# A change to a kernel

A Trainium2 kernel in raw Bass. Each change is traced through the code before it is run; then its result is given, and at the end why.

## The inputs

From the reference program:

~~~python
kernel_name = 'mk_vit_tower_d1_tok_img768_r4_41cbb2'
~~~

The reference program's inputs, by name, type and shape:

~~~text
x: float32 [64, 3, 224, 224]
L0_tok_W: float32 [192, 768]
L0_tok_b: float32 [192]
L0_tok_class_token: float32 [1, 192]
L0_tok_pos_embed: float32 [197, 192]
L0_attn_w_qkv: float32 [192, 576]
L0_attn_w_proj: float32 [192, 192]
L0_attn_b_proj: float32 [192]
L0_ffn_gumbel_weights: float32 [3]
L0_ffn_n1l_g: float32 [192]
L0_ffn_n1l_b: float32 [192]
L0_ffn_n1s_g: float32 [192]
L0_ffn_n1s_b: float32 [192]
L0_ffn_w_qkv: float32 [192, 576]
L0_ffn_w_proj: float32 [192, 192]
L0_ffn_b_proj: float32 [192]
L0_ffn_n2l_g: float32 [192]
L0_ffn_n2l_b: float32 [192]
L0_ffn_n2s_g: float32 [192]
L0_ffn_n2s_b: float32 [192]
L0_ffn_w_fc1: float32 [192, 768]
L0_ffn_b_fc1: float32 [768]
L0_ffn_w_fc2: float32 [768, 192]
L0_ffn_b_fc2: float32 [192]
~~~

## The kernel

This version passes the check below. Parts that the changes do not touch are left out, as marked.

~~~python
import concourse.bass as bass
from concourse import mybir
from contextlib import ExitStack
import numpy as np
B, NTOK, D = 64, 197, 192
HEADS, HD = 12, 16
HID = 4 * D
NP, PS, CH, IMG = 14, 16, 3, 224
T = 99
TI = 2 * T
TP = 2 * TI
PAIRS = B // 2
LARGE = PAIRS // 2
HC = HID // 128
NPASS = 5
KEEP_CH = [D, D // 2, D // 3]
KEEP_HEADS = [HEADS, HEADS // 2, HEADS // 3]
IMW = 2 * PS + IMG * NP
EPS = 1e-5
HT_SLOTS = 9
def attention(x):
    steps = []
    for k in range(12):
        steps.append((x, "score", k))
        if k >= 2 and k % 2 == 0:
            steps.append((x, "pv", k // 2 - 1))
# ... lines 27 to 36 stand in the diff
    out, j = [], 0
    for i, s in enumerate(a):
        out.append(s)
        while j < len(b) and (j + 1) * len(a) <= (i + 1) * len(b):
            out.append(b[j])
            j += 1
    return out + b[j:]
def mlp(branches):
    steps = []
    for n in range(branches):
# ... lines 47 to 70 stand in the diff
    x, what, n = step
    if what == "tok":
        return {"tok_made": 1, f"bank_read{turn}": 1}
    if what in ("xT", "v", "back", "proj", "mrow", "fc1", "fc2"):
# ... lines 75 to 86 left out
    if what in SCORE_STEPS:
# ... lines 88 to 90 left out
    if what == "norm":
        s = {"stats_ready": 2, "var_ready": 1, "rstd_ready": 1, "xn_ready": 1}
# ... lines 93 to 117 stand in the diff
            if what == "ot":
                self.turn[step] = self.turn[(x, "pv", 2 * n)]
# ... lines 120 to 131 left out
        self.per = so_far
        self.end = {k: self.start.get(k, 0) + self.count * so_far.get(k, 0) for k in {**start, **so_far}}
    def value(self, name, inside, it):
        base = self.start.get(name, 0) + inside
        per = self.per.get(name, 0)
        if self.count == 1 or per == 0:
            return base
        return (it - self.first) * per + base
# ... lines 140 to 145 stand in the diff
def make_phases():
    phases, start = [], dict(LEAD)
# ... lines 148 to 157 left out
def build(nc, I, out):
# ... lines 159 to 161 left out
    with ExitStack() as ctx:
        def sb(name, shape, dt=f32):
            return ctx.enter_context(nc.sbuf_tensor(name, shape, dt))
# ... lines 165 to 167 left out
        pos = sb("pos", [T, 2, D])
        w_tok = sb("w_tok", [2 * CH * PS, PS // 2, D])
        w_in = {x: sb(f"w_in_{x}", [128, NPASS, 3 * D], f32r) for x in "ab"}
        w_out = {x: sb(f"w_out_{x}", [128, NPASS, D], f32r) for x in "ab"}
# ... lines 172 to 175 left out
        const_out = {x: sb(f"const_out_{x}", [T, D]) for x in "ab"}
        const_fc2 = sb("const_fc2", [T, D])
# ... lines 178 to 186 stand in the diff
        fc1_raw = sb("fc1_raw", [128, HC])
        img = sb("img", [2 * CH * PS, IMW])
        xn = {x: sb(f"xn_{x}", [T, 4, D]) for x in "ab"}
        parts = {x: sb(f"parts_{x}", [128, 4 * 2 * D]) for x in "ab"}
        xT = {x: sb(f"xT_{x}", [128, 3, TP], f32r) for x in "ab"}
        qk_hi = {x: sb(f"qk_hi_{x}", [128, 3, TP]) for x in "ab"}
        q_st = {x: sb(f"q_st_{x}", [128, 6, TP], f32r) for x in "ab"}
        k_st = {x: sb(f"k_st_{x}", [128, 6, TP], f32r) for x in "ab"}
        vt = {x: sb(f"vt_{x}", [T, 4, HEADS, 32]) for x in "ab"}
# ... lines 196 to 201 stand in the diff
        stats = {x: sb(f"stats_{x}", [T, 4, 6]) for x in "ab"}
        mv = {x: sb(f"mv_{x}", [T, 4, 2]) for x in "ab"}
        ve = {x: sb(f"ve_{x}", [T, 2, 4]) for x in "ab"}
        rstd = {x: sb(f"rstd_{x}", [T, 2, 4]) for x in "ab"}
        rden = {x: sb(f"rden_{x}", [T, 4, HEADS]) for x in "ab"}
        carrier = sb("carrier", [1, 1 + len(LEAD)])
        neg_max = sb("neg_max", [T, 4, HEADS])
        max_rows = sb("max_rows", [HEADS, TP], f32r)
        xs = {x: parts[x][0:T, :].rearrange("p (t n) -> p t n", t=4) for x in "ab"}
# ... lines 211 to 216 stand in the diff
        names = sorted({n for p in phases for n in p.end})
        sem = {n: ctx.enter_context(nc.semaphore(n)) for n in names}
# ... lines 219 to 221 left out
        setup_done = ctx.enter_context(nc.semaphore("setup_done"))
        setup_link = ctx.enter_context(nc.semaphore("setup_link"))
        def slots(n):
            return stage[:, 0:3 * n].rearrange("p (s n) -> p s n", s=3)
        def raw(n, s):
# ... lines 227 to 236 stand in the diff
                        (rden["a"][0:2, 0, 0:6], I["tok_rows"][:, D:TI])] + [
                            (k_st["b"][64 * e + 48:64 * e + 49, t, :].bitcast(f32), one_row) for e in range(2) for t in range(6)]
            if task == "in_a":
                return [(slots(3 * D), I["w_in_a"])]
            if task == "in_b":
                return [(slots(3 * D), I["w_in_b"]), (gain[:, :], I[f"n1{set_}_g"]), (shift[:, :], I[f"n1{set_}_b"])]
            if task == "out_a":
# ... lines 244 to 260 stand in the diff
                at_load[k, task], at_task[k, task] = n_load, n_task
        def setup_sync(sp, k):
            for task in TASKS[k]:
                if at_task[k, task] > 1:
                    sp.wait_ge(setup_done, at_task[k, task] - 1)
                for dst, src in loads(k, task):
                    sp.dma_start(dst, src).then_inc(setup_in, 16)
        def setup_tensor(pe, k):
            mm = nc.tensor.matmul
            for task in TASKS[k]:
# ... lines 271 to 278 left out
                if task == "in_b":
                    for c in range(3):
                        mm(bank[:, 1, c:c + 1], raw(576, 0)[:, c * 128:(c + 1) * 128], shift[:, 0:1], start=True, stop=False)
                        mm(bank[:, 1, c:c + 1], raw_hi(576)[:, c * 128:(c + 1) * 128], shift[64:128, 1:2], start=False, stop=True)
                    for c, n in ((0, 128), (1, 64)):
# ... lines 284 to 290 stand in the diff
                if task in ("const_a", "const_b"):
                    last = mm(bank[0:T, 3, 0:D], ones[0:1, 0:T], bout_row[:, :], start=True, stop=task == "const_a")
# ... lines 293 to 295 left out
                if task == "fc1":
                    for n in range(phases[k].branches):
                        low = min(KEEP_CH[n], 128)
                        for m in range(HC):
                            at = bank[:, (0, 2, 3)[n], m:m + 1]
                            last = mm(at, stage[0:low, m * 128:(m + 1) * 128], shift[0:low, 0:1], start=True, stop=low < 128)
                            if low == 128:
# ... lines 303 to 309 stand in the diff
        def vbr(c):
# ... lines 311 to 319 stand in the diff
            def link(ins):
                links[0] += 1
                ins.then_inc(setup_link, 1)
                v.wait_ge(setup_link, links[0])
            def store(w, n):
                link(nc.vector.tensor_copy(w[:, 0:3, :], slots(n)))
                nc.vector.tensor_tensor(w[:, 3, :], raw(n, 0), w[:, 0, :].bitcast(f32), ALU.subtract)
                return nc.vector.tensor_tensor(w[64:128, 4, :], raw_hi(n), w[64:128, 1, :].bitcast(f32), ALU.subtract)
            for task in TASKS[k]:
# ... lines 329 to 337 stand in the diff
                                                   pos[:, :, :], ALU.add)
                if task in ("in_a", "in_b"):
# ... lines 340 to 348 left out
                        link(nc.vector.tensor_scalar(q, q, HD ** -0.5, None, ALU.mult))
                    last = store(w_in[task[-1]], 3 * D)
# ... lines 351 to 357 stand in the diff
                        link(nc.vector.tensor_tensor(b2_row[:, :], bank[0:1, 0, 0:D], b2_row[:, :], ALU.mult))
                    link(nc.vector.memset(stage[:, 3 * D:3 * D + 2 * T], 1.0))
# ... lines 360 to 364 left out
                if task == "fc1":
                    for n in range(phases[k].branches):
                        nc.vector.tensor_tensor(bias_fc1[:, n, :], bank[:, (0, 2, 3)[n], 0:HC], fc1_raw[:, :], ALU.add)
                    for s in range(3):
                        link(nc.vector.tensor_scalar(raw(HID, s), raw(HID, s), gain[:, s:s + 1], None, ALU.mult))
# ... lines 370 to 376 stand in the diff
                        at = 0
                        for n in range(3):
# ... lines 379 to 381 left out
                    last = nc.vector.tensor_copy(const_fc2[:, :], bank[0:T, 1, 0:D])
                last.then_inc(setup_done, 1)
        def tok_rows(v):
            nc.vector.tensor_copy(w_fc2[0:2, 0, 0:D - T], rows[0:2, D + T:2 * D])
# ... lines 386 to 396 stand in the diff
                        n += 3 + 1
                    if task == "in_b":
                        n += 3 + 3 + 1
                    if task == "out_a":
                        n += 1
                    if task == "out_b":
# ... lines 403 to 409 stand in the diff
            return nc.tensor.matmul(dst, lhs, rhs, start=first, stop=last)
        def by_feature(dst, x, w, col, width, n0=0, n=TP):
# ... lines 412 to 420 left out
        def unit(n):
            g, i, hp = n // 4, (n // 2) % 2, n % 2
            return g, i, hp, 2 * g + hp
# ... lines 424 to 430 stand in the diff
                for g in range(2):
                    for c in range(CH):
                        p = (g * CH + c) * PS
                        at = PS - g * (PS // 2)
                        sp.dma_start(img[p:p + PS, at:at + NP * IMG].rearrange("p (py w) -> p py w", w=IMG),
                                     I["x"][b, c].rearrange("(py ph) w -> ph py w", ph=PS)).then_inc(sem["img_in"], 16)
# ... lines 437 to 441 left out
                    sp.wait_ge(sem["pv_done"], v)
# ... lines 443 to 457 left out
        def tensor_step(pe, ph, step, it):
# ... lines 459 to 464 left out
            if what == "tok":
                bank_free()
                pe.wait_ge(sem["img_in"], ph.upto("img_in", ("a", "img", n), it))
                for u in range(2):
                    for j in range(PS // 2):
                        at = u * (T - 1) * PS + u * PS + j
                        ins = tile_mm(bank[0:T, t, u * D:(u + 1) * D], img[:, at:at + (T - 1) * PS + 1:PS],
                                      w_tok[:, j, :], j == 0, j == PS // 2 - 1)
                ins.then_inc(sem["tok_made"], 1)
# ... lines 474 to 480 stand in the diff
                ins.then_inc(sem[f"bank_full{t}"], 1)
            if what in ("qk", "v", "proj", "fc1"):
                bank_free()
                which = {"qk": 0, "v": 0, "proj": 1, "fc1": 2}[what]
                for c in range(3):
                    st = (x, "xT", 3 * which + c)
                    pe.wait_ge(sem[f"bank_read{ph.turn[st]}"], ph.upto(f"bank_read{ph.turn[st]}", st, it))
                if what == "qk":
                    ins = by_feature(bank[:, t, 0:TP], x, w_in[x], n * 128, D)
                if what == "fc1":
                    ins = by_feature(bank[:, t, 0:TP], x, w_fc1, n % HC * 128, KEEP_CH[n // HC])
# ... lines 492 to 495 left out
                ins.then_inc(sem[f"bank_full{t}"], 1)
            if what in SCORE_STEPS:
# ... lines 498 to 500 left out
                pe.wait_ge(sem[f"stack_in_{x}"], ph.upto(f"stack_in_{x}", (x, "stack", 0), it))
# ... lines 502 to 512 left out
                ins.then_inc(sem[f"score_full{t}"], 1)
            if what == "pv":
                g, i = n // 2, n % 2
                if i == 0:
                    bank_free()
                for hp in range(2):
                    st = (x, "score", 2 * n + hp)
                    pe.wait_ge(sem[f"score_read{ph.turn[st]}"], ph.upto(f"score_read{ph.turn[st]}", st, it))
                st = (x, "v", i)
                pe.wait_ge(sem[f"bank_read{ph.turn[st]}"], ph.upto(f"bank_read{ph.turn[st]}", st, it))
                for u in range(2):
                    keys = T - u
                    for hp in range(2):
                        for e in range(2):
# ... lines 527 to 533 stand in the diff
                st = (x, "ot", 2)
                pe.wait_ge(sem[f"bank_read{ph.turn[st]}"], ph.upto(f"bank_read{ph.turn[st]}", st, it))
                for g in range(3):
                    ins = nc.tensor.transpose(bank[0:T, t, g * 128:(g + 1) * 128], oT[x][:, g, n * T:(n + 1) * T], ident[:, :])
                ins.then_inc(sem[f"bank_full{t}"], 1)
            if what == "mrow":
                bank_free()
                for k in (10, 11):
                    st = ("b", "max", k)
                    pe.wait_ge(sem[f"score_read{ph.turn[st]}"], ph.upto(f"score_read{ph.turn[st]}", st, it))
                for tt in range(4):
                    ins = nc.tensor.transpose(bank[0:HEADS, t, tt * T:(tt + 1) * T], neg_max[:, tt, :], ident[0:T, 0:T])
                ins.then_inc(sem[f"bank_full{t}"], 1)
            if what == "fc2":
                bank_free()
                br, i = n // 2, n % 2
                st = ("b", "fc1", br * HC + HC - 1)
                for m in range(HC):
                    st = ("b", "fc1", br * HC + m)
                    pe.wait_ge(sem[f"bank_read{ph.turn[st]}"], ph.upto(f"bank_read{ph.turn[st]}", st, it))
                width, at = KEEP_CH[br], sum(KEEP_CH[:br])
                for u in range(2):
                    tt = 2 * i + u
                    for m in range(HC):
                        ins = tile_mm(bank[0:T, t, u * D:u * D + width], hid[:, (br * HC + m) % HT_SLOTS, tt * T:(tt + 1) * T],
                                      w_fc2[:, m, at:at + width], m == 0, m == HC - 1)
                ins.then_inc(sem[f"bank_full{t}"], 1)
        def full(eng, ph, step, it):
            t = ph.turn[step]
            eng.wait_ge(sem[f"bank_full{t}"], ph.upto(f"bank_full{t}", step, it))
# ... lines 564 to 571 stand in the diff
            if what == "xT" and n % 3 != 1:
                t = full(act, ph, step, it)
                nc.scalar.activation(xT[x][:, n % 3, :], bank[:, t, 0:TP], ACT.Identity).then_inc(sem[f"bank_read{t}"], 1)
# ... lines 575 to 579 left out
            if what == "v":
                t = full(act, ph, step, it)
                nc.scalar.activation(vt[x][:, 2 * n:2 * n + 2, :, 0:HD],
                                     bank[0:T, t, 0:2 * D].rearrange("p (u h d) -> p u h d", u=2, h=HEADS),
                                     ACT.Identity).then_inc(sem[f"bank_read{t}"], 1)
# ... lines 585 to 595 stand in the diff
                nc.scalar.activation(max_rows[:, :], bank[0:HEADS, t, 0:TP], ACT.Identity).then_inc(sem[f"bank_read{t}"], 1)
            if what == "fc1":
                t = full(act, ph, step, it)
                if n >= HT_SLOTS:
                    for i in range(2):
                        st = ("b", "fc2", 2 * ((n - HT_SLOTS) // HC) + i)
                        act.wait_ge(sem[f"bank_full{ph.turn[st]}"], ph.upto(f"bank_full{ph.turn[st]}", st, it))
                nc.scalar.activation(hid[:, n % HT_SLOTS, :], bank[:, t, 0:TP], ACT.Gelu,
                                     bias=bias_fc1[:, n // HC, n % HC:n % HC + 1]).then_inc(sem[f"bank_read{t}"], 1)
            if what == "out":
                for i in range(2):
                    st = ("b", "fc2", 2 * ph.branches - 2 + i)
                    act.wait_ge(sem[f"bank_read{ph.turn[st]}"], ph.upto(f"bank_read{ph.turn[st]}", st, it))
# ... lines 609 to 611 left out
                            .then_inc(sem["out_done"], 16)
        def wait_xn(eng, ph, step, it):
            x, _, n = step
            if n == 1:
                st = (x, "back", 3)
                t = ph.turn[st]
                eng.wait_ge(sem[f"bank_read{t}"], ph.upto(f"bank_read{t}", st, it))
            else:
                eng.wait_ge(sem["xn_ready"], ph.upto("xn_ready", (x, "norm", n // 2), it))
        def pool_step(pool, ph, step, it):
            x, what, n = step
            if what == "norm":
# ... lines 624 to 656 stand in the diff
                src = {("a", 0): h, ("b", 0): h2, ("b", 1): x2}[x, n]
# ... lines 658 to 667 stand in the diff
                    ins = nc.vector.bn_stats(stats[x][:, tt, :], src[:, tt, :])
                ins.then_inc(sem["stats_ready"], 1)
                v.wait_ge(sem["stats_ready"], ph.upto("stats_ready", step, it, 1))
                nc.vector.memset(carrier[:, 0:1], 0.0)
                for tt in range(4):
                    ins = nc.vector.bn_aggr(mv[x][:, tt, :], stats[x][:, tt, :])
                ins.then_inc(sem["stats_ready"], 1)
                v.wait_ge(sem["stats_ready"], ph.upto("stats_ready", step, it, 2))
                var = mv[x][:, :, 1]
                nc.vector.tensor_scalar(ve[x][:, 0, :], var, EPS, None, ALU.add)
# ... lines 678 to 692 stand in the diff
            if what == "qk":
                t = ph.turn[step]
                v.wait_ge(sem["qk_hi_ready"], ph.upto("qk_hi_ready", step, it))
                bias = bias_qk[:, n:n + 1] if x == "b" else 0.0
                nc.vector.scalar_tensor_tensor(qk_lo[x][:, n, :].bitcast(f32r), bank[:, t, 0:TP], bias, qk_hi[x][:, n, :],
                                               ALU.add, ALU.subtract).then_inc(sem[f"bank_read{t}"], 1)
# ... lines 699 to 705 left out
            if what == "ot":
                t = ph.turn[step]
                v.wait_ge(sem["pv_done"], ph.upto("pv_done", (x, "pv", 2 * n + 1), it))
# ... lines 709 to 712 left out
                else:
                    ins = nc.vector.tensor_copy(oT[x][:, n, :], bank[:, t, 0:TP])
# ... lines 715 to 720 stand in the diff
                nc.vector.tensor_tensor(xn[x][:, n, :].rearrange("p (h d) -> p h d", h=HEADS), o[:, :, 0:HD],
                                        rden[x][:, n, :].unsqueeze(2).to_broadcast([T, HEADS, HD]), ALU.mult)\
                    .then_inc(sem[f"bank_read{t}"], 1)
# ... lines 724 to 736 stand in the diff
                    dst, src = x2, y
                nc.vector.tensor_tensor(dst[:, 2 * n:2 * n + 2, :], bank[0:T, t, 0:2 * D].rearrange("p (u n) -> p u n", u=2),
                                        src[:, 2 * n:2 * n + 2, :], ALU.add).then_inc(sem[f"bank_read{t}"], 1)
# ... lines 740 to 752 stand in the diff
                eng.wait_ge(sem[f"bank_read{t}"], ph.upto(f"bank_read{t}", st, it))
        def run(eng, ph, do):
            if ph.count > 1:
                with eng.Fori(ph.first, ph.first + ph.count) as it:
                    for step in ph.steps:
# ... lines 758 to 763 left out
        for k, ph in enumerate(phases):
            with nc.Block() as block:
# ... lines 766 to 772 left out
                def _(pool):
                    if k == 0:
                        nc.gpsimd.memset(neg_half[:, :], -0.5).then_inc(init, 1)
                        nc.gpsimd.memset(vt["a"][:, :, :, :], 1.0).then_inc(init, 1)
                        nc.gpsimd.memset(vt["b"][:, :, :, :], 1.0).then_inc(init, 1)
                        nc.gpsimd.memset(img[:, :], 0.0).then_inc(init, 1)
                        nc.gpsimd.memset(one_row, 1.0).then_inc(init, 1)
                        pool.wait_ge(init, 6)
                    run(pool, ph, pool_step)
                @block.vector
                def _(v):
                    if k == 0:
                        nc.vector.memset(ones[:, :], 1.0).then_inc(init, 1)
                        for at, (name, lead) in enumerate(LEAD.items()):
                            nc.vector.memset(carrier[:, 1 + at:2 + at], 0.0).then_inc(sem[name], lead)
# ... lines 788 to 797 left out
                        act.wait_ge(sem["out_done"], ph.end["out_done"])
# ... lines 799 to 809 left out
    def get(name):
        return np.asarray(inputs[name])
# ... lines 812 to 818 left out
    pos = np.zeros((TI, D), f)
# ... lines 820 to 853 left out
~~~

## The check

Each version is built for the chip and then run in the instruction-level simulator with its race detector on. The run must end, and the outputs must be finite and agree with the reference within bounds. A version can fail by a data race, a semaphore race, a deadlock, NaN or inf, wrong values, a read of memory that it has not written, or a refusal by the build. The simulator fills memory that was never written with NaN and refuses most reads of bytes that still belong to an earlier tile.

## Change 1, to the kernel above

~~~diff
--- before.py
+++ after.py
@@ -27,10 +27,10 @@
             if (k // 2 - 1) % 2 == 1:
                 steps.append((x, "ot", (k // 2 - 1) // 2))
     return steps + [(x, "pv", 5), (x, "ot", 2)]
-def split(x, n):
-    return [(x, "split", n)] + [(x, "xT", 3 * n + c) for c in range(3)]
+def transposes(x, n):
+    return [(x, "xT", 3 * n + c) for c in range(3)]
 def project_in(x):
-    return [(x, "qk", 0), (x, "qk", 1), (x, "qk", 2), (x, "stack", 0), (x, "v", 0), (x, "v", 1)]
+    return transposes(x, 0) + [(x, "qk", c) for c in range(3)] + [(x, "stack", 0), (x, "v", 0), (x, "v", 1)]
 def back(x):
     return [(x, "back", t) for t in range(4)]
 def merge(a, b):
@@ -47,24 +47,37 @@
         steps += [("b", "fc1", n * HC + m) for m in range(HC)]
         steps += [("b", "fc2", 2 * n), ("b", "fc2", 2 * n + 1)]
     return steps
-A_HEAD = [("a", "img", 0), ("a", "tok", 0), ("a", "img", 1)]
-A_IN = [("a", "tok", 1), ("a", "norm", 0)]
-A_OUT = [("a", "proj", 0), ("a", "proj", 1)]
-B_IN = [("b", "norm", 0)] + split("b", 0) + project_in("b")
-B_MAX = [("b", "max", k) for k in range(12)] + [("b", "mrow", 0)]
-B_OUT = [("b", "proj", 0), ("b", "proj", 1), ("b", "norm", 1)]
+def body(branches):
+    att_a, att_b, maxes, fc = attention("a"), attention("b"), [("b", "max", k) for k in range(12)], mlp(branches)
+    def at(att, kind, k):
+        return [s[1:] for s in att].index((kind, k)) + 1
+    a8, b3, b7 = at(att_a, "score", 7), at(att_b, "score", 2), at(att_b, "score", 6)
+    return ([("b", "const", 0)] + project_in("b") + project_in("a") + [("a", "img", 0)]
+            + maxes[:4] + merge(maxes[4:], att_a[:a8]) + [("b", "mrow", 0)] + att_a[a8:]
+            + [("a", "tok", 0), ("a", "img", 1)] + back("a")
+            + att_b[:b3] + [("a", "split", 1)] + att_b[b3:]
+            + back("b") + [("b", "split", 1), ("a", "tok", 1)]
+            + transposes("b", 1) + [("b", "proj", 0), ("b", "proj", 1), ("b", "norm", 1)]
+            + transposes("a", 1) + [("a", "proj", 0), ("a", "proj", 1)]
+            + [("b", "split", 2), ("b", "sum", 0)] + transposes("b", 2) + fc[:2]
+            + [("b", "norm", 0)] + fc[2:4] + [("b", "split", 0)] + fc[4:6]
+            + [("a", "norm", 0), ("a", "split", 0)] + fc[6:] + [("b", "out", 0)])
+A_HEAD = [("a", "img", 0), ("a", "tok", 0), ("a", "img", 1), ("a", "tok", 1), ("a", "norm", 0), ("a", "split", 0)]
+B_NEXT = [("b", "norm", 0), ("b", "split", 0)]
 def order(kind, branches):
-    att_a, att_b = attention("a"), attention("b")
-    tail = split("b", 2) + mlp(branches) + [("b", "out", 0)]
+    if kind == "first":
+        return A_HEAD
+    steps = body(branches)
     if kind == "a":
-        return A_HEAD + A_IN + split("a", 0) + project_in("a") + att_a + back("a") + split("a", 1) + A_OUT
+        return [s for s in steps if s[0] == "a" or s in B_NEXT]
     if kind == "b":
-        return B_IN + B_MAX + att_b + back("b") + split("b", 1) + B_OUT + tail
-    cut = [att_b.index(("b", "ot", g)) + 1 for g in (0, 1)]
-    return (A_HEAD + B_IN + A_IN + split("a", 0) + project_in("a") + B_MAX + att_a
-            + att_b[:cut[0]] + back("a") + att_b[cut[0]:cut[1]] + split("a", 1) + att_b[cut[1]:]
-            + back("b") + split("b", 1) + B_OUT + A_OUT + tail)
-PHASES = [("a", 0, 1, -1), ("ab", 1, LARGE, 0), ("ab", 3, PAIRS - LARGE - 1, LARGE), ("b", 3, 1, PAIRS - 1)]
+        return [s for s in steps if s[0] == "b" and s not in B_NEXT]
+    if kind == "last":
+        return [s for s in steps if s not in A_HEAD]
+    return steps
+PHASES = [("first", 0, 1, -2), ("a", 0, 1, -1), ("ab", 1, LARGE, 0), ("ab", 3, PAIRS - LARGE - 2, LARGE),
+          ("last", 3, 1, PAIRS - 2), ("b", 3, 1, PAIRS - 1)]
+LARGE_PHASE, SMALL = 2, 3
 BANK_STEPS = ("tok", "xT", "qk", "v", "pv", "back", "proj", "mrow", "fc1", "fc2")
 SCORE_STEPS = ("score", "max")
 def signals(step, turn):
@@ -93,25 +106,29 @@
         if (x, n) == ("a", 0):
             s["hb_ready"] = 1
         if (x, n) == ("b", 0):
-            s.update(y_ready=1, yb_ready=1)
-        if (x, n) == ("b", 1):
-            s.update(f_half=1, f_ready=1)
+            s.update(y_ready=1, hc_ready=1)
         return s
     if what == "split":
-        return {"hi_ready": 1, "split_done": 3}
+        return {"hi_ready": 1, f"split_done_{x}": 3}
+    if what == "sum":
+        return {"f_half": 1, "f_ready": 1}
+    if what == "const":
+        return {"yb_ready": 1}
     if what == "stack":
         return {f"stack_in_{x}": 24 * 16}
     if what == "out":
         return {"out_done": 4 * 16}
     raise KeyError(what)
-LEAD = {"out_done": 1, "f_ready": 1}
+LEAD = {"out_done": 1}
 class Phase:
     def __init__(self, spec, start):
         self.kind, self.branches, self.count, self.first = spec
         self.steps = order(self.kind, self.branches)
         self.start = dict(start)
         self.turn, self.before, self.after = {}, {}, {}
-        banks = scores = probs = 0
+        self.pos = {step: i for i, step in enumerate(self.steps)}
+        self.weights = [step for step in self.steps if step[1] == "score"]
+        banks = scores = 0
         so_far = {}
         for step in self.steps:
             x, what, n = step
@@ -140,6 +157,14 @@
     def upto(self, name, step, it, k=None):
         inside = self.after[step].get(name, 0) if k is None else self.before[step].get(name, 0) + k
         return self.value(name, inside, it)
+    def seen(self, name, by, step, it, k=None):
+        if by in self.pos and self.pos[by] < self.pos[step]:
+            return self.upto(name, by, it, k)
+        if self.count == 1:
+            return self.start.get(name) or None
+        inside = self.after[by].get(name, 0) if k is None else self.before[by].get(name, 0) + k
+        assert self.start[name] + inside > self.per[name]
+        return self.value(name, inside - self.per[name], it)
     def ahead(self, name, step, it):
         v = self.value(name, self.before[step].get(name, 0), it)
         return None if isinstance(v, int) and v == 0 else v
@@ -178,9 +203,6 @@
         gain = sb("gain", [128, 3])
         shift = sb("shift", [128, 3])
         v_bias = sb("v_bias", [128, 2])
-        rows = sb("rows", [3, 2 * D])
-        bout_row = sb("bout_row", [1, D])
-        b2_row = sb("b2_row", [1, D])
         gum_row = sb("gum_row", [1, 3])
         gum_col = sb("gum_col", [3, 1])
         gum_all = sb("gum_all", [128, 3])
@@ -196,6 +218,7 @@
         probs = sb("probs", [T, 4, 2, TP])
         h = sb("h", [T, 4, D])
         h2 = sb("h2", [T, 4, D])
+        h2c = sb("h2c", [T, 4, D])
         y = sb("y", [T, 4, D])
         x2 = sb("x2", [T, 4, D])
         hid = sb("hid", [128, HT_SLOTS, TP])
@@ -211,6 +234,9 @@
         qk_lo = {x: parts[x][:, 0:3 * TP].rearrange("p (c n) -> p c n", c=3) for x in "ab"}
         oT = qk_hi
         stage = hid[:, :, :].rearrange("p s n -> p (s n)")
+        rows = hid[0:3, 7, 0:2 * D]
+        bout_row = hid[0:1, 6, 0:D]
+        b2_row = hid[0:1, 6, D:2 * D]
         one_row = hid[0:1, HT_SLOTS - 1, :]
         score_ps = ctx.enter_context(nc.psum_tensor("score_ps", [128, 4, 512], f32))
         bank = ctx.enter_context(nc.psum_tensor("bank", [128, 4, 512], f32))
@@ -227,10 +253,10 @@
             return stage[:, s * n:(s + 1) * n]
         def raw_hi(n):
             return stage[64:128, n:2 * n]
-        TASKS = {0: ["tok", "in_a", "out_a", "const_a"], 1: ["in_b", "out_b", "const_b", "fc1", "fc2"],
-                 2: ["in_b", "out_b", "const_b", "fc1", "fc2"], 3: []}
+        B_TASKS = ["in_b", "out_b", "const_b", "fc1", "fc2"]
+        TASKS = {0: ["tok", "in_a", "out_a", "const_a"], 1: [], 2: B_TASKS, 3: B_TASKS, 4: [], 5: []}
         def loads(k, task):
-            set_ = "l" if k == 1 else "s"
+            set_ = "l" if k == LARGE_PHASE else "s"
             if task == "tok":
                 return [(w_tok[:, :, :], I["w_tok"]), (pos[:, :, :], I["pos"]), (ident[:, :], I["ident"]),
                         (rows[0:2, 0:D], I["cls_b"]), (rows[0:2, D:D + D], I["tok_rows"][:, 0:D]),
@@ -244,17 +270,17 @@
                 return [(slots(D), I["w_out_a"]), (bout_row[:, :], I["b_out_a"])]
             if task == "out_b":
                 more = [(rows[:, 0:D], I["keep_cols"]), (hid[0:3, 3, 0:3 * 128], I["keep_rows"]),
-                        (gum_col[:, :], I["gum_col"])] if k == 2 else []
+                        (gum_col[:, :], I["gum_col"])] if k == SMALL else []
                 return [(slots(D), I["w_out_b"]), (bout_row[:, :], I["b_out_b"]), (b2_row[:, :], I["b_fc2"])] + more
             if task == "fc1":
                 return [(slots(HID), I["w_fc1"]), (gain[:, :], I[f"n2{set_}_g"]), (shift[:, :], I[f"n2{set_}_b"]),
                         (fc1_raw[:, :], I["b_fc1"])]
             if task == "fc2":
                 return [(stage[:, 0:HC * D].rearrange("p (m n) -> p m n", m=HC), I["w_fc2"])] + (
-                    [(gum_row[:, :], I["gum_row"])] if k == 2 else [])
+                    [(gum_row[:, :], I["gum_row"])] if k == SMALL else [])
             return []
         at_load, at_task, n_load, n_task = {}, {}, 0, 0
-        for k in range(4):
+        for k in range(len(PHASES)):
             for task in TASKS[k]:
                 n_load += 16 * len(loads(k, task))
                 n_task += 1
@@ -284,7 +310,7 @@
                         at = 2 * D + c * 128
                         mm(bank[128 - n:128, 2, c:c + 1], raw(576, 0)[:, at:at + n], shift[:, 0:1], start=True, stop=False)
                         last = mm(bank[128 - n:128, 2, c:c + 1], raw_hi(576)[:, at:at + n], shift[64:128, 1:2], start=False, stop=True)
-                if task == "out_b" and k == 2:
+                if task == "out_b" and k == SMALL:
                     pe.wait_ge(setup_link, link_at["cols"])
                     for s in range(3):
                         last = mm(bank[:, s, 0:D], hid[0:3, 3, s * 128:(s + 1) * 128], rows[0:3, 0:D], start=True, stop=True)
@@ -303,7 +329,7 @@
                                 last = mm(at, raw_hi(HID)[:, m * 128:(m + 1) * 128], shift[64:128, 1:2], start=False, stop=True)
                 if task == "fc2":
                     last = mm(bank[0:T, 1, 0:D], ones[0:1, 0:T], b2_row[:, :], start=True, stop=True)
-                    if k == 2:
+                    if k == SMALL:
                         last = mm(bank[:, 0, 0:3], ones[:, :], gum_row[:, :], start=True, stop=True)
                 if last is not None:
                     last.then_inc(setup_sums, 1)
@@ -311,9 +337,9 @@
             return stage[(0, 64)[c]:128, 3 * D + c * T:3 * D + (c + 1) * T]
         HAS_SUMS = {"tok", "in_b", "const_a", "const_b", "fc1", "fc2"}
         at_sums, n_sums = {}, 0
-        for k in range(4):
+        for k in range(len(PHASES)):
             for task in TASKS[k]:
-                n_sums += task in HAS_SUMS or (task == "out_b" and k == 2)
+                n_sums += task in HAS_SUMS or (task == "out_b" and k == SMALL)
                 at_sums[k, task] = n_sums
         link_at = {"cols": None}
         def setup_vector(v, k, links):
@@ -329,9 +355,9 @@
                 v.wait_ge(setup_in, at_load[k, task])
                 if task == "tok":
                     link(tok_rows(v))
-                if task == "out_b" and k == 2:
+                if task == "out_b" and k == SMALL:
                     link(nc.vector.tensor_scalar(rows[:, 0:D], rows[:, 0:D], gum_col[:, 0:1], None, ALU.mult))
-                if task in HAS_SUMS or (task == "out_b" and k == 2):
+                if task in HAS_SUMS or (task == "out_b" and k == SMALL):
                     v.wait_ge(setup_sums, at_sums[k, task])
                 if task == "tok":
                     last = nc.vector.tensor_tensor(pos[:, :, :], bank[0:T, 0, 0:2 * D].rearrange("p (u n) -> p u n", u=2),
@@ -351,7 +377,7 @@
                 if task == "out_a":
                     last = store(w_out["a"], D)
                 if task == "out_b":
-                    if k == 2:
+                    if k == SMALL:
                         for s in range(3):
                             link(nc.vector.tensor_tensor(raw(D, s), bank[:, s, 0:D], raw(D, s), ALU.mult))
                         link(nc.vector.tensor_tensor(bout_row[:, :], bank[0:1, 0, 0:D], bout_row[:, :], ALU.mult))
@@ -370,7 +396,7 @@
                     last = store(w_fc1, HID)
                 if task == "fc2":
                     src = stage[:, 0:HC * D].rearrange("p (m n) -> p m n", m=HC)
-                    if k == 1:
+                    if k == LARGE_PHASE:
                         nc.vector.tensor_copy(w_fc2[:, :, 0:D], src)
                     else:
                         link(nc.vector.tensor_copy(gum_all[:, :], bank[:, 0, 0:3]))
@@ -386,11 +412,11 @@
             return nc.vector.tensor_copy(w_fc2[0:2, 0, D - T:T], rden["a"][0:2, 0, 0:6])
         def count_links():
             n = 0
-            for k in range(4):
+            for k in range(len(PHASES)):
                 for task in TASKS[k]:
                     if task == "tok":
                         n += 1
-                    if task == "out_b" and k == 2:
+                    if task == "out_b" and k == SMALL:
                         link_at["cols"] = n + 1
                         n += 1 + 5
                     if task == "in_a":
@@ -403,7 +429,7 @@
                         n += 1 + 2 + 1
                     if task == "fc1":
                         n += 3 + 1
-                    if task == "fc2" and k == 2:
+                    if task == "fc2" and k == SMALL:
                         n += 1
         count_links()
         def tile_mm(dst, lhs, rhs, first, last):
@@ -424,7 +450,7 @@
         def sync_step(sp, ph, step, it):
             x, what, n = step
             if what == "img":
-                b = n if ph.kind == "a" else sp.snap(2 * (it + 1) + n)
+                b = 2 * (it + 2) + n if ph.count == 1 else sp.snap(2 * (it + 2) + n)
                 made = ph.ahead("tok_made", step, it)
                 if made is not None:
                     sp.wait_ge(sem["tok_made"], made)
@@ -474,7 +500,7 @@
             if what == "xT":
                 bank_free()
                 s = (x, "split", n // 3)
-                pe.wait_ge(sem["split_done"], ph.upto("split_done", s, it))
+                pe.wait_ge(sem[f"split_done_{x}"], ph.seen(f"split_done_{x}", s, step, it))
                 c = n % 3
                 for tt in range(4):
                     ins = nc.tensor.transpose(bank[:, t, tt * T:(tt + 1) * T], xs[x][:, tt, c * 128:(c + 1) * 128], ident[0:T, 0:T])
@@ -527,7 +553,8 @@
                             qd = 2 * hp + e
                             ins = tile_mm(bank[32 * qd:32 * qd + 32, t, i * TI:(i + 1) * TI],
                                           vt[x][0:keys, 2 * i + u, 4 * g + qd, :],
-                                          probs[0:keys, (2 * n + hp) % 4, e, u * TI:(u + 1) * TI], u == 0, u == 1)
+                                          probs[0:keys, ph.weights.index((x, "score", 2 * n + hp)) % 4, e, u * TI:(u + 1) * TI],
+                                          u == 0, u == 1)
                 ins.then_inc(sem["pv_done"], 1)
             if what == "back":
                 bank_free()
@@ -564,8 +591,22 @@
             return t
         def scalar_step(act, ph, step, it):
             x, what, n = step
+            if (x, what, n) == ("b", "norm", 0):
+                for i in range(2):
+                    st = ("a", "proj", i)
+                    act.wait_ge(sem[f"bank_read{ph.turn[st]}"], ph.upto(f"bank_read{ph.turn[st]}", st, it))
+                val = ph.ahead("f_half", step, it)
+                if val is not None:
+                    act.wait_ge(sem["f_half"], val)
+                nc.scalar.activation(h2c[:, :, :], h2[:, :, :], ACT.Identity).then_inc(sem["hc_ready"], 1)
             if what == "split":
                 wait_xn(act, ph, step, it)
+                if n == 1:
+                    act.wait_ge(sem[f"stack_in_{x}"], ph.upto(f"stack_in_{x}", (x, "stack", 0), it))
+                else:
+                    st = (x, "xT", 5 if n == 2 or x == "a" else 8)
+                    if st in ph.pos:
+                        act.wait_ge(sem[f"bank_full{ph.turn[st]}"], ph.upto(f"bank_full{ph.turn[st]}", st, it))
                 nc.scalar.activation(xs[x][:, :, 0:128].bitcast(f32r), xn[x][:, :, 0:128], ACT.Identity)
                 nc.scalar.activation(xs[x][:, :, 192:256].bitcast(f32r), xn[x][:, :, 128:D], ACT.Identity)\
                     .then_inc(sem["hi_ready"], 1)
@@ -585,11 +626,16 @@
             if what == "score":
                 t = ph.turn[step]
                 act.wait_ge(sem[f"score_full{t}"], ph.upto(f"score_full{t}", step, it))
-                v = ph.upto("pv_done", (x, "pv", (n - 4) // 2), it) if n >= 4 else ph.ahead("pv_done", step, it)
+                w = ph.weights.index(step)
+                if w >= 4:
+                    x4, _, n4 = ph.weights[w - 4]
+                    v = ph.upto("pv_done", (x4, "pv", n4 // 2), it)
+                else:
+                    v = ph.ahead("pv_done", step, it)
                 if v is not None:
                     act.wait_ge(sem["pv_done"], v)
                 func, bias = (ACT.Square, 1.0) if x == "a" else (ACT.Exp, 0.0)
-                nc.scalar.activation(probs[:, n % 4, :, :], score_ps[0:T, 2 * t:2 * t + 2, 0:TP], func, bias=bias)\
+                nc.scalar.activation(probs[:, w % 4, :, :], score_ps[0:T, 2 * t:2 * t + 2, 0:TP], func, bias=bias)\
                     .then_inc(sem[f"score_read{t}"], 1)
             if what == "mrow":
                 t = full(act, ph, step, it)
@@ -624,33 +670,40 @@
                 pool.wait_ge(sem["var_ready"], ph.upto("var_ready", step, it))
                 nc.gpsimd.tensor_tensor(rstd[x][:, :, :], ve[x][:, :, :], neg_half[:, :].rearrange("p (a b) -> p a b", a=2),
                                         ALU.pow).then_inc(sem["rstd_ready"], 1)
-                if (x, n) == ("a", 0):
+                if x == "a":
                     pool.wait_ge(sem["xn_ready"], ph.upto("xn_ready", step, it))
-                    nc.gpsimd.tensor_tensor(h[:, :, :], h[:, :, :], const_out["a"][:, :].unsqueeze(1).to_broadcast([T, 4, D]),
+                    val = ph.ahead("hc_ready", step, it)
+                    if val is not None:
+                        pool.wait_ge(sem["hc_ready"], val)
+                    nc.gpsimd.tensor_tensor(h2[:, :, :], h[:, :, :], const_out["a"][:, :].unsqueeze(1).to_broadcast([T, 4, D]),
                                             ALU.add).then_inc(sem["hb_ready"], 1)
-                if (x, n) == ("b", 0):
-                    pool.wait_ge(sem["y_ready"], ph.upto("y_ready", step, it))
-                    nc.gpsimd.tensor_tensor(y[:, :, :], y[:, :, :], const_out["b"][:, :].unsqueeze(1).to_broadcast([T, 4, D]),
-                                            ALU.add).then_inc(sem["yb_ready"], 1)
-                if (x, n) == ("b", 1):
-                    pool.wait_ge(sem["xn_ready"], ph.upto("xn_ready", step, it))
-                    nc.gpsimd.tensor_tensor(x2[:, :, :], x2[:, :, :], h2[:, :, :], ALU.add).then_inc(sem["f_half"], 1)
-                    pool.wait_ge(sem["f_half"], ph.upto("f_half", step, it))
-                    nc.gpsimd.tensor_tensor(x2[:, :, :], x2[:, :, :], const_fc2[:, :].unsqueeze(1).to_broadcast([T, 4, D]),
-                                            ALU.add).then_inc(sem["f_ready"], 1)
+            if what == "const":
+                pool.wait_ge(sem["y_ready"], ph.seen("y_ready", ("b", "norm", 0), step, it))
+                nc.gpsimd.tensor_tensor(y[:, :, :], y[:, :, :], const_out["b"][:, :].unsqueeze(1).to_broadcast([T, 4, D]),
+                                        ALU.add).then_inc(sem["yb_ready"], 1)
+            if what == "sum":
+                pool.wait_ge(sem["xn_ready"], ph.upto("xn_ready", ("b", "norm", 1), it))
+                pool.wait_ge(sem["hc_ready"], ph.seen("hc_ready", ("b", "norm", 0), step, it))
+                nc.gpsimd.tensor_tensor(x2[:, :, :], x2[:, :, :], h2c[:, :, :], ALU.add).then_inc(sem["f_half"], 1)
+                pool.wait_ge(sem["f_half"], ph.upto("f_half", step, it))
+                nc.gpsimd.tensor_tensor(x2[:, :, :], x2[:, :, :], const_fc2[:, :].unsqueeze(1).to_broadcast([T, 4, D]),
+                                        ALU.add).then_inc(sem["f_ready"], 1)
             if what == "split":
                 pool.wait_ge(sem["hi_ready"], ph.upto("hi_ready", step, it))
                 nc.gpsimd.tensor_tensor(xs[x][:, :, 128:192].bitcast(f32r), xn[x][:, :, 0:64], xs[x][:, :, 0:64], ALU.subtract)\
-                    .then_inc(sem["split_done"], 1)
+                    .then_inc(sem[f"split_done_{x}"], 1)
                 nc.gpsimd.tensor_tensor(xs[x][:, :, 256:320].bitcast(f32r), xn[x][:, :, 64:128], xs[x][:, :, 64:128], ALU.subtract)\
-                    .then_inc(sem["split_done"], 1)
+                    .then_inc(sem[f"split_done_{x}"], 1)
                 nc.gpsimd.tensor_tensor(xs[x][:, :, 320:384].bitcast(f32r), xn[x][:, :, 128:D], xs[x][:, :, 192:256], ALU.subtract)\
-                    .then_inc(sem["split_done"], 1)
+                    .then_inc(sem[f"split_done_{x}"], 1)
         def vector_step(v, ph, step, it):
             x, what, n = step
             if what == "tok":
                 t = ph.turn[step]
                 v.wait_ge(sem["tok_made"], ph.upto("tok_made", step, it))
+                val = ph.ahead("hb_ready", step, it)
+                if val is not None:
+                    v.wait_ge(sem["hb_ready"], val)
                 nc.vector.tensor_tensor(h[:, 2 * n:2 * n + 2, :], bank[0:T, t, 0:2 * D].rearrange("p (u n) -> p u n", u=2),
                                         pos[:, :, :], ALU.add).then_inc(sem[f"bank_read{t}"], 1)
             if what == "norm":
@@ -658,10 +711,7 @@
                 if (x, n) == ("a", 0):
                     wait_own(v, ph, [("a", "tok", i) for i in range(2)], it)
                 if (x, n) == ("b", 0):
-                    for s in range(4):
-                        val = ph.ahead(f"bank_read{s}", ph.steps[0], it)
-                        if val is not None:
-                            v.wait_ge(sem[f"bank_read{s}"], val)
+                    wait_own(v, ph, [("a", "proj", i) for i in range(2)], it)
                 if (x, n) == ("b", 1):
                     wait_own(v, ph, [("b", "proj", i) for i in range(2)], it)
                 for tt in range(4):
@@ -678,15 +728,16 @@
                 two = (1.0 + EPS, EPS * EPS) if (x, n) == ("b", 0) else (1.0, EPS)
                 nc.vector.tensor_scalar(ve[x][:, 1, :], var, two[0], two[1], ALU.mult, ALU.add).then_inc(sem["var_ready"], 1)
                 v.wait_ge(sem["rstd_ready"], ph.upto("rstd_ready", step, it))
+                read_xn(v, ph, step, it)
+                for tt in range(4):
+                    ins = nc.vector.tensor_scalar(xn[x][:, tt, :], src[:, tt, :], mv[x][:, tt, 0:1], rstd[x][:, 1, tt:tt + 1],
+                                                  ALU.subtract, ALU.mult)
+                ins.then_inc(sem["xn_ready"], 1)
                 if (x, n) == ("b", 0):
                     for tt in range(4):
                         ins = nc.vector.tensor_scalar(y[:, tt, :], src[:, tt, :], mv[x][:, tt, 0:1], rstd[x][:, 0, tt:tt + 1],
                                                       ALU.subtract, ALU.mult)
                     ins.then_inc(sem["y_ready"], 1)
-                for tt in range(4):
-                    ins = nc.vector.tensor_scalar(xn[x][:, tt, :], src[:, tt, :], mv[x][:, tt, 0:1], rstd[x][:, 1, tt:tt + 1],
-                                                  ALU.subtract, ALU.mult)
-                ins.then_inc(sem["xn_ready"], 1)
             if what == "xT" and n % 3 == 1:
                 t = full(v, ph, step, it)
                 nc.vector.tensor_copy(xT[x][:, 1, :], bank[:, t, 0:TP]).then_inc(sem[f"bank_read{t}"], 1)
@@ -715,6 +766,8 @@
                 ins.then_inc(sem[f"bank_read{t}"], 1)
             if what == "back":
                 t = full(v, ph, step, it)
+                if n == 0:
+                    read_xn(v, ph, step, it)
                 o = bank[0:T, t, 0:3 * 128].rearrange("p (h d) -> p h d", h=HEADS)
                 nc.vector.reciprocal(rden[x][:, n, :], o[:, :, HD]).then_inc(sem["rden_ready"], 1)
                 v.wait_ge(sem["rden_ready"], ph.upto("rden_ready", step, it))
@@ -724,13 +777,10 @@
             if what == "proj":
                 t = full(v, ph, step, it)
                 if x == "a":
-                    v.wait_ge(sem["hb_ready"], ph.upto("hb_ready", ("a", "norm", 0), it))
-                    val = ph.ahead("f_ready", step, it)
-                    if val is not None:
-                        v.wait_ge(sem["f_ready"], val)
-                    dst, src = h2, h
+                    v.wait_ge(sem["hb_ready"], ph.seen("hb_ready", ("a", "norm", 0), step, it))
+                    dst = src = h2
                 else:
-                    v.wait_ge(sem["yb_ready"], ph.upto("yb_ready", ("b", "norm", 0), it))
+                    v.wait_ge(sem["yb_ready"], ph.upto("yb_ready", ("b", "const", 0), it))
                     val = ph.ahead("out_done", step, it)
                     if val is not None:
                         v.wait_ge(sem["out_done"], val)
@@ -740,13 +790,17 @@
             if what == "fc2":
                 t = full(v, ph, step, it)
                 br, i = n // 2, n % 2
-                v.wait_ge(sem["f_ready"], ph.upto("f_ready", ("b", "norm", 1), it))
+                v.wait_ge(sem["f_ready"], ph.upto("f_ready", ("b", "sum", 0), it))
                 if br:
                     wait_own(v, ph, [("b", "fc2", n - 2)], it)
                 w = KEEP_CH[br]
                 acc = x2[:, 2 * i:2 * i + 2, 0:w]
                 nc.vector.tensor_tensor(acc, bank[0:T, t, 0:2 * D].rearrange("p (u n) -> p u n", u=2)[:, :, 0:w],
                                         acc, ALU.add).then_inc(sem[f"bank_read{t}"], 1)
+        def read_xn(eng, ph, step, it):
+            val = ph.ahead(f"split_done_{step[0]}", step, it)
+            if val is not None:
+                eng.wait_ge(sem[f"split_done_{step[0]}"], val)
         def wait_own(eng, ph, steps, it):
             for st in steps:
                 t = ph.turn[st]
~~~

### Trace

1. Hunks in order.
 - `split` becomes `transposes`. `project_in` now begins with the xT steps. `body` and `B_NEXT` are new, `A_HEAD` and `order` are changed, and the phases go from four to six.
 - `signals`: `split_done_a`/`split_done_b`, `hc_ready`, and new steps `sum` and `const`. `LEAD` loses `f_ready`. `Phase` gains `pos`, `weights` and `seen`.
 - SBUF: `rows`, `bout_row` and `b2_row` become views of `hid`; `h2c` is added.
 - Setup: `TASKS` keys and the `SMALL`/`LARGE_PHASE` names.
 - Sync: image index `2 * (it + 2) + n`. Tensor: the xT wait and the probs slot in pv.
 - Scalar: an h2c copy, extra split waits, probs slots by `weights`. Pool: h2 = h + const, plus `const` and `sum`.
 - Vector: an `hb_ready` wait in tok, y after xn, `read_xn`, proj in place on h2, new waits.

2. Do the pairs line up? LARGE is 16 and PAIRS is 32. "first" has it=-2 and images 0,1; "a" has it=-1 and images 2,3. Phase 2 runs it 0..15 with images 4..35; phase 3 has count 14, it 16..29, images 36..63. "last" (30) drops `A_HEAD`, and "b" (31) drops all a-steps. Pair j has its head at it=j-2, its a-body at j-1 and its b-body at j. No image is missed.

3. Do the `hid` views collide with `stage`? A slot is 396 columns. `bout_row` is at 2376..2567, `b2_row` at 2568..2759, `rows` at 2772..3155 and `one_row` from 3168. The largest stage load is `slots(HID)`, ending at 2304; in_a/in_b end at 1728, and keep_rows occupies 1188..1571. All are disjoint, and `b2_row` survives the fc1 load. Removed space is 1536+768+768 = 3072 bytes per partition, and `h2c` is 4*192*4 = 3072, so space is even.

4. Does `seen` give the right counts?
 - `split_done_a`: "first" leaves 3. In "a", xT a0 comes before split a0, so it gets start = 3. After "a" the count is 9. In phase 2, `after` is 6 and `per` is 6, so the wait is 9 on the first trip, 57 at it=8 and 99 at it=15.
 - `split_done_b`: "a" leaves 3. Phase 2 has `after` = 9 and `per` = 9, giving 3, then 12; the assertion 3+9 > 9 holds.
 - `hb_ready`: start is 1 in "a" and 2 in phase 2, as proj a needs.
 - `y_ready`: start is 1 in phase 2, so `const` waits for 1 on the first trip.
 These values name the intended producer.

5. Is h2 safe between its users? The a-norm on Pool writes h2 after `xn_ready` of that norm, which Vector raises later in its FIFO than the y reads of b-norm 0. It also waits `hc_ready`, so the scalar copy has read h2. The copy waits for proj a's `bank_read`, and for `f_half` so the old h2c has been consumed. Proj a waits `hb_ready`. h is rewritten by tok only after `hb_ready`. This chain closes.

6. Do xs, qk_lo and xn overlap unsafely? Split 1 waits `stack_in_x`, after which qk_lo has been read. The other splits wait the `bank_full` of the last xT transposes, and matmul-class work on TensorE completes in order. xn overwrites go through `read_xn`, and `split_done_x` follows the scalar reads through `hi_ready`. Closed.

7. Do the probs slots rotate correctly? In phase 2 there are 24 scores, a then b, and 24 % 4 = 0. b score 0 is w=12, which uses slot 0 and waits pv of a score 8, namely pv a 4, already issued. At w<4 the wait is `ahead` on all earlier `pv_done`. Closed.

8. Where does the moved read of `const_out["b"]` get its bytes? Formerly Pool added it inside b-norm 0, after `pool.wait_ge(sem["y_ready"], ph.upto("y_ready", step, it))`. That increment came from Vector in the same phase, behind Vector's setup, so it also ordered the read after setup. Now `("b", "const", 0)` is the first step of `body`, and its only wait is `ph.seen("y_ready", ("b", "norm", 0), step, it)`, which step 4 gives as 1 in phase 2. That count was reached in phase 1, "a", by `B_NEXT`.

9. Does anything else hold Pool back? `TASKS` puts "out_b" and "const_b" at k=2 and k=3; k=0 has only the a tasks and k=1 none. So `const_out["b"]` gets its first values from setup at k=2, which needs DMA loads, matmuls into bank 3 and a Vector store. The printed Pool body is `if k == 0:` with memsets and `pool.wait_ge(init, 6)`, then `run(pool, ph, pool_step)`. No `setup_done` wait stands there, and no hunk adds one. A barrier between Blocks would order the previous phase, not this phase's setup, since `ones` is memset and `setup_vector` takes k within the same phase's engines. The exact line calling `setup_vector` is left out, but the bank use by setup and the per-phase weights place it ahead of Vector's run in the phase.

10. Follow it at phase 2. Pool's wait for 1 passes at once, and it reads `const_out["b"]` while Vector's store of the same bytes still lies behind the "in_b" and "out_b" loads. Read and write have no path between them. On the likely schedule the read precedes the first write, so it meets never-written bytes. At phase 3 the same happens against the rewritten table: `y_ready` is 17 already, so Pool may add the LARGE table's constant or the new one.

11. Does PE have the same loss? In phase 2 its first run steps are now xT b0, with `split_done_b` already at 3, so transposes can write the first banks while Vector reads `bank[0:T, 1, 0:D]` for `const_fc2`. Earlier, b's xT followed a norm on Vector, behind setup. Whether PE waits `setup_done` before its run is in left-out lines, so this is only possible. The Trainium skill's PSUM page names a TensorE write beside a VectorE read of one bank and quadrant as a collision.

12. Are `sum` and the a-norm addition exposed alike? `sum` waits `xn_ready` of b-norm 1 in this phase, after Vector's setup, so `const_fc2` is ordered. `const_out["a"]` dates from phase 0 and follows that phase's Vector `xn_ready`. Both close; only `const` lost its order.

13. Weighing. "first" and "a" trace clean. At the third phase Pool's read of `const_out["b"]` and Vector's setup write are unordered on every schedule, which a race detector should report. A read of the unwritten table is the consequence on the likely schedule and might be reported instead; the PE bank overlap is a second possible race. The forecast is a failure by a data race.

Verdict before the run: it fails with a data race (chance of passing: 7 in 100).

### Result

The version read memory that it had not written, or went out of bounds.

~~~text
RuntimeError: Attempt to read data for sbuf tensor const_out_b (id: 20) accessed memory that's uninitialized
~~~

## Trying a fix

Step 10 found it: Pool's `const` step passes its `y_ready` wait of 1 and reads `const_out_b` (id 20, as the message names it) before the setup at k=2 stores it. A `setup_done` wait ahead of Pool's run supplies the order, at k=3 too.

~~~diff
--- before.py
+++ after.py
@@ -833,4 +833,6 @@
                         nc.gpsimd.memset(one_row, 1.0).then_inc(init, 1)
                         pool.wait_ge(init, 6)
+                    if TASKS[k]:
+                        pool.wait_ge(setup_done, at_task[k, TASKS[k][-1]])
                     run(pool, ph, pool_step)
                 @block.vector
~~~

The last task of each phase's setup follows its `const_b` store, so its `setup_done` count orders Pool's read after both table writes. Setup needs nothing from Pool but the memsets, which stand before the new wait, so no cycle is seen. No space is added. PE's first xT steps likely already wait in left-out lines, since the old phase began with a tok into the banks. A fault hidden behind the first one, in the carried counts or tiles, remains the main risk. Chance of passing: 66 in 100.

The patched version passed the check.

The pass confirms that ordering Pool behind setup clears the unwritten read; the patched version was not run on a chip. The patch cures the fault but over-orders: "const_b" is done at `setup_done` 7 and 12, while the patch waits for 9 and 14. It gives up an overlap of `const` with the fc1 and fc2 setup. "each phase's setup follows its `const_b` store" is false for phase 0, whose last task is "const_a". PE's wait was a guess at left-out lines.

## Why change 1 failed

A wait orders a read only behind what its producer had done or itself waited for when it raised that count. In the passing kernel the add waited for `ph.upto("y_ready", step, it)`, a count that Vector raised in the same phase, in its norm, after its setup. That wait therefore protected the constant as well as `y`. The call of `setup_vector` stands in left-out lines. Its place ahead of Vector's run is inferred from the weights and tables that the run reads.

With `seen`, the count for the first trip of phase 2 comes from `B_NEXT` in phase "a", and `TASKS` is empty there, so it says nothing of the setup that follows.

A chip would be harmed too (not run). The Trainium skill's architecture page says engines run in parallel and synchronize only through semaphores, so Pool would add whatever bytes lay there.

The trace in hindsight. Steps 8 to 10 reached the cause; step 13 named the wrong failure. It ranked first a race "unordered on every schedule, which a race detector should report", and put the unwritten table second as something that "might be reported instead".

That assumed, without checking, that the race report comes before the read itself is refused. Step 10 had already shown the wait passing "at once", with the store still behind the "in_b" and "out_b" loads. The check given at the start lists a read of memory that the version has not written as its own failure. Phase 2 is the first phase whose `TASKS` holds "const_b", so this read meets never-written bytes. In phase 3 the table is already written, and there a race would be the fitting answer.

Step 3's "All are disjoint" is too wide: keep_rows at 1188..1571 lies inside the in_b load, which ends at 1728, and inside the fc1 load. Those loads belong to different tasks, and `setup_sync` waits for the earlier task's `setup_done` before each load. The three new views do lie apart from the loads.

Step 11's possible overlap of PE with setup is unconfirmed. The patched version adds no setup wait for PE and passes with the race detector on, so PE's wait for setup likely stands in left-out lines.

To carry over. When a wait is changed so that an earlier increment meets it, check which other writes the old count also covered; here they were the setup writes of the same phase. If the early read comes before the first write of those bytes, forecast an unwritten read ahead of a race.
